# A change to a kernel

A Trainium2 kernel in Tile. Each change is traced through the code before it is run; then its result is given, and at the end why.

## The reference

~~~python
import numpy as np
import jax
import jax.numpy as jnp
def _softmax(x, axis=-1):
    return jax.nn.softmax(x, axis=axis)
def _gelu(x):
    return jax.nn.gelu(x, approximate=True)
def _silu(x):
    return jax.nn.silu(x)
def _sigmoid(x):
    return jax.nn.sigmoid(x)
def _layernorm(x, axis=-1, eps=1e-05):
    m = jnp.mean(x, axis=axis, keepdims=True)
    v = jnp.var(x, axis=axis, keepdims=True)
    return (x - m) / jnp.sqrt(v + eps)
def _scatter_add(tgt, idx, src, axis=0):
    return tgt.at[idx].add(src)
def _segment_sum(src, seg, n):
    return jax.ops.segment_sum(src, seg, n)
kernel_name = 'mk_prb_d1_jaxref_r2_11a9bf'
def setup_inputs(seed: int=0):
    np.random.seed(seed)
    _w = jnp.asarray
    def _L0_attn_setup():
        import jax, jax.numpy as jnp
        import numpy as np
        B, S, E = (2, 1024, 512)
        H, W_SIZE = (16, 128)
        D = E // H
        key = jax.random.key(seed)
        ks = jax.random.split(key, 7)
        std = 1.0 / np.sqrt(E)
        return {'x': jax.random.normal(ks[0], (B, S, E), dtype=jnp.float32), 'Wq': jax.random.normal(ks[1], (E, E), dtype=jnp.float32) * std, 'bq': jax.random.normal(ks[2], (E,), dtype=jnp.float32) * std, 'Wk': jax.random.normal(ks[3], (E, E), dtype=jnp.float32) * std, 'bk': jax.random.normal(ks[4], (E,), dtype=jnp.float32) * std, 'Wv': jax.random.normal(ks[5], (E, E), dtype=jnp.float32) * std, 'bv': jax.random.normal(ks[6], (E,), dtype=jnp.float32) * std}
    _L0_attn_in = _L0_attn_setup()
    def _L0_ffn_setup():
        import math
        import jax, jax.numpy as jnp
        import numpy as np
        CAPACITY_FACTOR = 1.25
        key = jax.random.key(seed)
        ks = jax.random.split(key, 5)
        B, S, H, F, E = (4, 2048, 512, 512, 32)
        scale_in = 1.0 / math.sqrt(H)
        scale_mid = 1.0 / math.sqrt(F)
        return {'x': jax.random.normal(ks[0], (B, S, H), dtype=jnp.float32), 'w_router': jax.random.normal(ks[1], (H, E), dtype=jnp.float32) * scale_in, 'w_gate': jax.random.normal(ks[2], (E, H, F), dtype=jnp.float32) * scale_in, 'w_up': jax.random.normal(ks[3], (E, H, F), dtype=jnp.float32) * scale_in, 'w_down': jax.random.normal(ks[4], (E, F, H), dtype=jnp.float32) * scale_mid}
    _L0_ffn_in = _L0_ffn_setup()
    _d = {'L0_attn_x': _L0_attn_in['x'], 'L0_attn_Wq': _L0_attn_in['Wq'], 'L0_attn_bq': _L0_attn_in['bq'], 'L0_attn_Wk': _L0_attn_in['Wk'], 'L0_attn_bk': _L0_attn_in['bk'], 'L0_attn_Wv': _L0_attn_in['Wv'], 'L0_attn_bv': _L0_attn_in['bv'], 'L0_ffn_w_router': _L0_ffn_in['w_router'], 'L0_ffn_w_gate': _L0_ffn_in['w_gate'], 'L0_ffn_w_up': _L0_ffn_in['w_up'], 'L0_ffn_w_down': _L0_ffn_in['w_down']}
    _x0 = _d['L0_attn_x']
    _d['L0_attn_x'] = jax.random.normal(jax.random.fold_in(jax.random.key(seed), 1), (8, 1024, 512), dtype=_x0.dtype)
    del _x0
    return _d
def reference(L0_attn_x, L0_attn_Wq, L0_attn_bq, L0_attn_Wk, L0_attn_bk, L0_attn_Wv, L0_attn_bv, L0_ffn_w_router, L0_ffn_w_gate, L0_ffn_w_up, L0_ffn_w_down):
    def _L0_attn_ref(x, Wq, bq, Wk, bk, Wv, bv):
        import jax, jax.numpy as jnp
        import numpy as np
        B, S, E = (2, 1024, 512)
        H, W_SIZE = (16, 128)
        D = E // H
        b, s, e = x.shape
        scale = jnp.float32(D) ** (-0.5)
        q = (x @ Wq.T + bq).reshape(b, H, s, D)
        k = (x @ Wk.T + bk).reshape(b, H, s, D)
        v = (x @ Wv.T + bv).reshape(b, H, s, D)
        i = jnp.arange(s)[:, None]
        j = jnp.arange(s)[None, :]
        mask = (j >= i - W_SIZE) & (j < i + W_SIZE)
        qk = jnp.einsum('bhid,bhjd->bhij', q, k)
        scores = jnp.where(mask, qk, 0.0) * scale
        probs = jax.nn.softmax(scores, axis=-1)
        out = jnp.einsum('bhij,bhjd->bhid', probs, v)
        out = out.transpose(0, 2, 1, 3).reshape(b, s, e)
        return out
    def _L0_ffn_ref(x, w_router, w_gate, w_up, w_down):
        import math
        import jax, jax.numpy as jnp
        import numpy as np
        CAPACITY_FACTOR = 1.25
        B, S, H = x.shape
        E = w_gate.shape[0]
        T = B * S
        C = int(math.ceil(CAPACITY_FACTOR * T / E))
        xt = x.reshape(T, H)
        logits = xt @ w_router
        probs = jax.nn.softmax(logits, axis=-1)
        top1 = jnp.argmax(probs, axis=-1)
        gate = jnp.take_along_axis(probs, top1[:, None], axis=1)[:, 0]
        onehot = jax.nn.one_hot(top1, E, dtype=jnp.int32)
        pos = jnp.cumsum(onehot, axis=0)[jnp.arange(T), top1] - 1
        accepted = pos < C
        slot = jnp.where(accepted, top1 * C + pos, E * C)
        buf = jnp.zeros((E * C + 1, H), dtype=x.dtype).at[slot].set(xt)
        buf = buf[:E * C].reshape(E, C, H)
        g = jnp.einsum('ech,ehf->ecf', buf, w_gate)
        u = jnp.einsum('ech,ehf->ecf', buf, w_up)
        y = jnp.einsum('ecf,efh->ech', jax.nn.silu(g) * u, w_down)
        out_tok = y.reshape(E * C, H)[jnp.clip(slot, 0, E * C - 1)]
        out_tok = jnp.where(accepted[:, None], out_tok * gate[:, None], 0.0)
        return (xt + out_tok).reshape(B, S, H)
    x = L0_attn_x
    xn = _layernorm(x, axis=-1)
    x = x + _L0_attn_ref(xn, L0_attn_Wq, L0_attn_bq, L0_attn_Wk, L0_attn_bk, L0_attn_Wv, L0_attn_bv) + _L0_ffn_ref(xn, L0_ffn_w_router, L0_ffn_w_gate, L0_ffn_w_up, L0_ffn_w_down)
    return x
_drawn_inputs = setup_inputs
def setup_inputs(seed=0):
    import zlib
    import numpy as np
    out = dict(_drawn_inputs(seed))
    spreads = {}
    factors = {'L0_attn_Wq': 2.833, 'L0_attn_bq': 8.0, 'L0_attn_bk': 8.0, 'L0_attn_bv': 8.0}
    for name, (base, spread) in spreads.items():
        noise = np.random.default_rng([zlib.crc32(name.encode()), seed]).standard_normal(out[name].shape)
        drawn = base * np.exp(spread * noise) if base else spread * noise
        out[name] = jnp.asarray(drawn.astype(out[name].dtype))
    for name, factor in factors.items():
        out[name] = (out[name] * factor).astype(out[name].dtype)
    return out
~~~

## The kernel

This version passes the check below.

~~~python
from contextlib import ExitStack
import concourse.bass as bass
import concourse.tile as tile
from concourse import mybir
from concourse.masks import make_identity
from concourse._compat import with_exitstack
F32 = mybir.dt.float32
F32R = mybir.dt.float32r
I32 = mybir.dt.int32
AF = mybir.ActivationFunctionType
ALU = mybir.AluOpType
AX = mybir.AxisListType
PSUM = bass.MemoryType.PSUM
DRAM = bass.MemoryType.DRAM
P = 128
D = 32
LN_EPS = 1e-5
FAR = float(1 << 22)
@with_exitstack
def kernel_body(
    ctx: ExitStack,
    tc: tile.TileContext,
    x: bass.AP,
    wqkv: list,
    bqk: bass.AP,
    bv: bass.AP,
    w_router: bass.AP,
    w_gate: bass.AP,
    w_up: bass.AP,
    w_down: bass.AP,
    out: bass.AP,
    B: int,
):
    nc = tc.nc
    T, E = x.shape
    S = T // B
    NE = w_router.shape[1]
    FF = w_gate.shape[2]
    NT = S // P
    KC = E // P
    FC = FF // P
    NCK = E // D
    TPB = P // NCK
    U = 512
    NU = T // U
    PU = U // P
    HS = NT // 2
    C = -(-5 * T // (4 * NE))
    QN = -(-C // P)
    QROWS = [min(P, C - q * P) for q in range(QN)]
    ROWS = P * NE * QN
    scale = D ** -0.5
    const = ctx.enter_context(tc.tile_pool(name="const", bufs=1))
    dram = ctx.enter_context(tc.tile_pool(name="dram", bufs=1, space=DRAM))
    xn_d = dram.tile([T, E], F32, name="xn_d")
    tab_d = dram.tile([ROWS, 2], I32, name="tab_d")
    ident = const.tile([P, P], F32, name="ident")
    make_identity(nc, ident)
    ones = const.tile([P, P], F32, name="ones")
    nc.gpsimd.memset(ones, 1.0)
    eps = const.tile([P, 1], F32, name="eps")
    nc.gpsimd.memset(eps, LN_EPS)
    mask = const.tile([P, 3 * P], F32, name="mask")
    nc.gpsimd.memset(mask, 1.0)
    nc.gpsimd.affine_select(
        out=mask[:, 0:P], in_=mask[:, 0:P], pattern=[[1, P]], compare_op=ALU.is_ge,
        fill=0.0, base=0, channel_multiplier=-1,
    )
    nc.gpsimd.affine_select(
        out=mask[:, 2 * P :], in_=mask[:, 2 * P :], pattern=[[-1, P]], compare_op=ALU.is_gt,
        fill=0.0, base=0, channel_multiplier=1,
    )
    tri = mask[:, 0:P]
    eid = const.tile([P, NE], F32, name="eid")
    nc.gpsimd.iota(
        eid, pattern=[[1, NE]], base=-NE, channel_multiplier=0, allow_small_or_imprecise_dtypes=True
    )
    pair = const.tile([P, B * NT, 2], I32, name="pair")
    pair_f = pair.bitcast(F32)
    nc.gpsimd.iota(pair[:, :, 0], pattern=[[P, B * NT]], base=0, channel_multiplier=1)
    row_i = const.tile([P, B * NT], I32, name="row_i")
    count = const.tile([P, NE], F32, name="count")
    nc.gpsimd.memset(count, 0.0)
    far_keys = const.tile([P, HS, 2, 2], F32, name="far_keys")
    nc.gpsimd.memset(far_keys, float(S - 3 * P))
    nc.gpsimd.memset(far_keys[:, 0, :, 0], float(S - 2 * P))
    nc.gpsimd.memset(far_keys[:, HS - 1, :, 1], float(S - 2 * P))
    tab = const.tile([P, NE * QN, 2], I32, name="tab")
    nc.gpsimd.memset(tab, 0)
    nc.gpsimd.iota(tab[:, :, 0], pattern=[[1, NE * QN]], base=T, channel_multiplier=NE * QN)
    tab_rows = tab_d.rearrange("(p r) c -> p r c", p=P)
    def load_raw(pool, w, name):
        t = pool.tile([P, KC, E], F32, tag="raw", name=f"raw_{name}")
        nc.sync.dma_start(out=t, in_=w.rearrange("(k p) f -> p k f", p=P))
        return t
    def split(pool, tag, name, raw):
        hi = pool.tile([P, KC, E], F32R, tag=f"{tag}h", name=f"{name}_h")
        lo = pool.tile([P, KC, E], F32R, tag=f"{tag}l", name=f"{name}_l")
        for h in range(2):
            ks = slice(h * KC // 2, (h + 1) * KC // 2)
            nc.scalar.copy(hi[:, ks], raw[:, ks])
            nc.vector.tensor_sub(lo[:, ks], raw[:, ks], hi[:, ks].bitcast(F32))
        return hi, lo
    with ExitStack() as ph:
        wp = ph.enter_context(tc.tile_pool(name="wqkv", bufs=1))
        xp = ph.enter_context(tc.tile_pool(name="xp", bufs=2))
        xtp = ph.enter_context(tc.tile_pool(name="xtp", bufs=1))
        stg = ph.enter_context(tc.tile_pool(name="stg", bufs=2))
        stk = ph.enter_context(tc.tile_pool(name="stk", bufs=2))
        vp = ph.enter_context(tc.tile_pool(name="vp", bufs=2))
        prob = ph.enter_context(tc.tile_pool(name="prob", bufs=2))
        ptp = ph.enter_context(tc.tile_pool(name="ptp", bufs=1))
        rout = ph.enter_context(tc.tile_pool(name="rout", bufs=1))
        small = ph.enter_context(tc.tile_pool(name="small", bufs=3))
        ps_s = ph.enter_context(tc.tile_pool(name="ps_s", bufs=3, space=PSUM))
        ps_t = ph.enter_context(tc.tile_pool(name="ps_t", bufs=2, space=PSUM))
        ps_o = ph.enter_context(tc.tile_pool(name="ps_o", bufs=1, space=PSUM))
        ps_m = ph.enter_context(tc.tile_pool(name="ps_m", bufs=2, space=PSUM))
        waiting = []
        turn = [0]
        def later(fn, turns):
            waiting.append((turn[0] + turns, fn))
        def tick():
            turn[0] += 1
            for item in [w for w in waiting if w[0] <= turn[0]]:
                waiting.remove(item)
                item[1]()
        mv_of = {}
        def load_x(b, t, name):
            xt = xp.tile([P, E], F32, tag="x", name=f"{name}_{b}_{t}")
            nc.sync.dma_start(out=xt, in_=x[b * S + t * P : b * S + (t + 1) * P, :])
            return xt
        def stats(b, tiles):
            if b not in mv_of:
                mv_of[b] = small.tile([P, NT, 2], F32, tag="mv", name=f"mv_{b}", bufs=2)
            xt = load_x(b, tiles[0], "xs")
            for t in tiles:
                nxt = load_x(b, t + 1, "xs") if t < tiles[-1] else None
                yield
                st = small.tile([P, 6], F32, tag="st", name=f"st_{b}_{t}")
                nc.vector.bn_stats(st, xt)
                nc.vector.bn_aggr(mv_of[b][:, t, :], st)
                xt = nxt
            ts = slice(tiles[0], tiles[-1] + 1)
            yield
            nc.scalar.activation(mv_of[b][:, ts, 1], mv_of[b][:, ts, 1], AF.Sqrt, bias=eps)
            yield
            nc.vector.reciprocal(mv_of[b][:, ts, 1], mv_of[b][:, ts, 1])
        def norm(b, tiles):
            mv = mv_of[b]
            xt = load_x(b, tiles[0], "xl")
            store = None
            for t in tiles:
                if store:
                    store()
                nxt = load_x(b, t + 1, "xl") if t < tiles[-1] else None
                yield
                xn = xp.tile([P, E], F32, tag="xn", name=f"xn_{b}_{t}")
                nc.vector.tensor_scalar(
                    xn, xt, mv[:, t, 0:1], mv[:, t, 1:2], ALU.subtract, ALU.mult
                )
                nc.gpsimd.tensor_add(xt, xt, xn)
                rows = slice(b * S + t * P, b * S + (t + 1) * P)
                def store(rows=rows, xn=xn, xt=xt):
                    nc.sync.dma_start(out=xn_d[rows, :], in_=xn)
                    nc.sync.dma_start(out=out[rows, :], in_=xt)
                xt = nxt
            yield
            store()
            normed[0] += len(tiles)
        normed = [0]
        def layer_norm(b, tiles):
            yield from stats(b, tiles)
            yield from norm(b, tiles)
        TR, MM = 109, 216
        def all_norms():
            for b in range(1, B):
                yield from layer_norm(b, range(NT))
        norms = all_norms()
        w_sb = []
        routes = []
        lg_of = {}
        qk_of, v_of = {}, {}
        xh = xtp.tile([P, KC, U], F32R, name="xh")
        xl = xtp.tile([P, KC, U], F32R, name="xl")
        xn_of = {}
        def load_xn(u, t):
            if u < NU:
                xn = xp.tile([P, E], F32, tag="xr", name=f"xr_{u}_{t}")
                nc.sync.dma_start(out=xn, in_=xn_d[u * U + t * P : u * U + (t + 1) * P, :])
                xn_of[u, t] = xn
        def transposes(u, t):
            if u < NU:
                xn = xn_of.pop((u, t))
                pt = ps_m.tile([P, KC, P], F32, tag="m", name=f"ptx_{u}_{t}")
                for k in range(KC):
                    nc.tensor.transpose(pt[:, k, :], xn[:, k * P : (k + 1) * P], ident)
                ts = slice(t * P, (t + 1) * P)
                nc.vector.tensor_copy(xh[:, :, ts], pt)
                nc.vector.tensor_sub(xl[:, :, ts], pt, xh[:, :, ts].bitcast(F32))
        def need(u):
            while normed[0] < (u + 1) * U // P and u < NU:
                next(norms, None)
        def project(u):
            b, n0 = u * U // S, u * U % S // P
            if u == 0:
                for t in range(PU):
                    load_xn(0, t)
                    yield 0
                    transposes(0, t)
                    yield 3 * MM
            if b not in lg_of:
                lg_of[b] = rout.tile([P, NT, NE], F32, tag="lg", name=f"lg_{b}", bufs=2)
            pl = ps_m.tile([2 * NE, U], F32, tag="m", name=f"pl_{u}")
            for k in range(KC):
                for j, r in enumerate((xh, xl)):
                    nc.tensor.matmul(
                        pl, wr_sb[:, k, :], r[:, k, :],
                        start=(k == 0 and j == 0), stop=(k == KC - 1 and j == 1),
                    )
                if k % 2:
                    yield 4 * MM
            lt = stg.tile([2 * NE, U], F32, tag="vs", name=f"lt_{u}", bufs=1)
            nc.scalar.copy(lt, pl)
            qk_of[u] = []
            for i in range(2):
                qk_d = dram.tile([2, E, U], F32, name=f"qk_{u}_{i}")
                qk_of[u].append(qk_d)
                wh, wl = w_sb[i]
                for cb in range(KC):
                    fs = slice(cb * P, (cb + 1) * P)
                    pm = ps_m.tile([P, U], F32, tag="m", name=f"pm_{u}_{i}_{cb}")
                    for k in range(KC):
                        for j, (l, r) in enumerate(((wh, xh), (wh, xl), (wl, xh))):
                            nc.tensor.matmul(
                                pm, l[:, k, fs], r[:, k, :],
                                start=(k == 0 and j == 0), stop=(k == KC - 1 and j == 2),
                            )
                        if k == KC - 1:
                            st = stg.tile([P, 2, U], F32R, tag="st", name=f"st_{u}_{i}_{cb}")
                            bias = bqk_sb[:, i, cb : cb + 1]
                            nc.vector.tensor_scalar_add(st[:, 0], pm, bias)
                            nc.vector.scalar_tensor_tensor(
                                st[:, 1], pm, bias, st[:, 0].bitcast(F32), ALU.add, ALU.subtract
                            )
                            later(lambda o=qk_d[:, fs, :].rearrange("h p t -> p h t"), s=st.bitcast(F32):
                                  nc.sync.dma_start(out=o, in_=s), 2)
                        yield 3 * MM
            pg = ps_m.tile([P, PU, 2, NE], F32, tag="m", name=f"pg_{u}")
            for t in range(PU):
                nc.tensor.transpose(
                    pg[:, t].rearrange("p h e -> p (h e)"), lt[:, t * P : (t + 1) * P],
                    ident[: 2 * NE, : 2 * NE],
                )
            lg = lg_of[b][:, n0 : n0 + PU, :]
            nc.scalar.copy(lg, pg[:, :, 1, :])
            nc.vector.tensor_tensor(lg, lg, pg[:, :, 0, :], ALU.add)
            yield 3 * MM
            need(u + 1)
            wh, wl = w_sb[2]
            v_d = dram.tile([U, E], F32, name=f"v_{u}")
            v_of[u] = v_d
            for t in range(PU):
                load_xn(u + 1, t)
                ts = slice(t * P, (t + 1) * P)
                pm = ps_m.tile([P, E], F32, tag="m", name=f"pv_{u}_{t}")
                for k in range(KC):
                    for j, (l, r) in enumerate(((xh, wh), (xh, wl), (xl, wh))):
                        nc.tensor.matmul(
                            pm, l[:, k, ts], r[:, k, :],
                            start=(k == 0 and j == 0), stop=(k == KC - 1 and j == 2),
                        )
                    if k == KC - 1:
                        vs = stg.tile([P, E], F32, tag="vs", name=f"vs_{u}_{t}", bufs=1)
                        nc.vector.tensor_tensor(vs, pm, bv_sb, ALU.add)
                        later(lambda o=v_d[ts, :], s=vs: nc.sync.dma_start(out=o, in_=s), 2)
                    yield 3 * MM
                transposes(u + 1, t)
                yield KC * TR
            if n0 + PU == NT:
                routes.append(route(b))
        def route(b):
            lg = lg_of.pop(b)
            def wide(v):
                return v.unsqueeze(2).to_broadcast([P, NT, NE])
            red = small.tile([P, NT], F32, tag="red", name=f"red_{b}")
            nc.vector.tensor_reduce(red, lg, AX.X, ALU.max)
            yield
            pr = rout.tile([P, NT, NE], F32, tag="pr", name=f"pr_{b}")
            nc.gpsimd.tensor_tensor(pr, lg, wide(red), ALU.subtract)
            yield
            nc.scalar.activation(pr, pr, AF.Exp)
            yield
            nc.vector.tensor_reduce(red, pr, AX.X, ALU.add)
            yield
            nc.vector.reciprocal(red, red)
            nc.gpsimd.tensor_tensor(pr, pr, wide(red), ALU.mult)
            yield
            gate = small.tile([P, NT], F32, tag="gate", name=f"gate_{b}")
            nc.vector.tensor_reduce(gate, pr, AX.X, ALU.max)
            cols = slice(b * NT, (b + 1) * NT)
            nc.gpsimd.tensor_copy(pair_f[:, cols, 1], gate)
            hot = rout.tile([P, NT, NE], F32, tag="hot", name=f"hot_{b}")
            eids = eid.unsqueeze(1).to_broadcast([P, NT, NE])
            yield
            nc.vector.tensor_tensor(hot, pr, wide(gate), ALU.is_equal)
            nc.gpsimd.tensor_tensor(hot, hot, eids, ALU.mult)
            yield
            top = small.tile([P, NT], F32, tag="top", name=f"top_{b}")
            nc.vector.tensor_reduce(top, hot, AX.X, ALU.min)
            yield
            nc.vector.tensor_tensor(hot, eids, wide(top), ALU.is_equal)
            yield
            before = rout.tile([P, NT, NE], F32, tag="before", name=f"before_{b}")
            nc.gpsimd.tensor_copy(before[:, 0, :], count)
            for t in range(1, NT):
                nc.gpsimd.tensor_add(before[:, t, :], before[:, t - 1, :], hot[:, t - 1, :])
            nc.gpsimd.tensor_add(count, before[:, NT - 1, :], hot[:, NT - 1, :])
            yield
            yield
            ps = ps_m.tile([P, NT, NE], F32, tag="m", name=f"pos_{b}")
            psf = ps.rearrange("p t e -> p (t e)")
            nc.tensor.matmul(psf, tri, hot.rearrange("p t e -> p (t e)"), start=True, stop=False)
            nc.tensor.matmul(psf, ones, before.rearrange("p t e -> p (t e)"), start=False, stop=True)
            nc.vector.tensor_tensor(hot, hot, ps, ALU.mult)
            yield
            pos = small.tile([P, NT], F32, tag="pos", name=f"pos_{b}")
            nc.vector.tensor_reduce(pos, hot, AX.X, ALU.add)
            yield
            nq = NE * QN
            row = small.tile([P, NT], F32, tag="row", name=f"row_{b}")
            add = small.tile([P, QN + 1, NT], F32, tag="add", name=f"add_{b}")
            for q in range(1, QN):
                nc.vector.tensor_scalar(
                    add[:, q], pos, q * P + 0.5, float(1 - P * nq), ALU.is_gt, ALU.mult
                )
            nc.vector.tensor_scalar(add[:, QN], pos, C + 0.5, FAR, ALU.is_gt, ALU.mult)
            nc.vector.tensor_scalar_mul(add[:, 0], pos, float(nq))
            nc.vector.tensor_scalar_mul(row, top, float(QN))
            yield
            for q in range(QN + 1):
                nc.gpsimd.tensor_add(row, row, add[:, q])
            nc.gpsimd.tensor_copy(row_i[:, cols], row)
            for t in range(b * NT, (b + 1) * NT):
                yield
                nc.gpsimd.indirect_dma_start(
                    out=tab_d[:, :],
                    out_offset=bass.IndirectOffsetOnAxis(ap=row_i[:, t : t + 1], axis=0),
                    in_=pair[:, t, :],
                    in_offset=None,
                    bounds_check=ROWS - 1,
                    oob_is_err=False,
                )
        class Pair:
            pass
        def g_of(s, g):
            h, t = g // 2, g % 2 * HS + s
            return h, t, max(t - 1, 0), min(t + 2, NT)
        def fetch(n):
            u, t = n // PU, n % PU
            pr = Pair()
            pr.n = n
            pr.raw = []
            for i, parts in enumerate(((0, 0, 1), (0, 1, 0))):
                raw = stk.tile([3 * D, NCK, P], F32, tag="raw", name=f"raw_{n}_{i}")
                src = qk_of[u][i][:, :, t * P : (t + 1) * P].rearrange("h (c d) t -> h d c t", d=D)
                for s, part in enumerate(parts):
                    nc.sync.dma_start(out=raw[s * D : (s + 1) * D], in_=src[part])
                pr.raw.append(raw)
            pr.v = vp.tile([P, 2 * NT, D], F32, tag="v", name=f"v_{n}", bufs=3)
            nc.sync.dma_start(
                out=pr.v,
                in_=v_of[u][t * P : (t + 1) * P, :].rearrange(
                    "(hb ti) (c d) -> (ti c) hb d", ti=TPB, d=D
                ),
            )
            return pr
        def relay(pr, piece):
            i, h = piece % 2, piece // 2
            if h == 0:
                o = stk.tile([3 * D, 2 * NT, P], F32R, tag=f"qk{i}", name=f"qk_{pr.n}_{i}")
                pr.qk.append(o)
            src = pr.raw[i].rearrange("p c (hb ti) -> p hb ti c", ti=TPB)
            dst = pr.qk[i].rearrange("p hb (ti c) -> p hb ti c", ti=TPB)
            hs = slice(h * NT, (h + 1) * NT)
            nc.vector.tensor_copy(dst[:, hs], src[:, hs])
        def far_values(pr):
            v4 = pr.v.rearrange("p (h t) d -> p t h d", h=2)
            rest = vp.tile([P, HS, 2, 2, D], F32, tag="rest", name=f"rest_{pr.n}", bufs=1)
            def r(t):
                return rest[:, t % HS, :, t // HS, :]
            add = nc.gpsimd.tensor_add
            nc.gpsimd.tensor_copy(r(NT - 3), v4[:, NT - 1])
            for t in range(NT - 4, -1, -1):
                add(r(t), r(t + 1), v4[:, t + 2])
            nc.gpsimd.tensor_copy(r(NT - 2), v4[:, 0])
            for t in range(2, NT - 2):
                add(r(t), r(t), r(NT - 2))
                add(r(NT - 2), r(NT - 2), v4[:, t - 1])
            add(r(NT - 1), r(NT - 2), v4[:, NT - 3])
            pr.rest = rest
        def far_sums(pr):
            ps = ps_m.tile([P, HS * 4 * D], F32, tag="m", name=f"psr_{pr.n}")
            nc.tensor.matmul(
                ps, ones, pr.rest.rearrange("p s h f d -> p (s h f d)"), start=True, stop=True
            )
            pr.rs = vp.tile([P, HS * 4, D], F32, tag="rs", name=f"rs_{pr.n}")
            nc.scalar.copy(pr.rs, ps.rearrange("p (a d) -> p a d", d=D))
        W3 = 3 * P
        def scores(pr, s, g):
            h, t, j0, j1 = g_of(s, g)
            w = (j1 - j0) * P
            if g == 0:
                pr.p[s] = prob.tile([P, 4, W3], F32, tag="p", name=f"p_{pr.n}_{s}", bufs=3)
                pr.mx[s] = small.tile([P, 4], F32, tag="mx", name=f"mx_{pr.n}_{s}")
            ps = ps_s.tile([P, W3], F32, tag="s", name=f"s_{pr.n}_{s}_{g}")
            nc.tensor.matmul(
                ps[:, :w], pr.qk[0][:, h * NT + t, :], pr.qk[1][:, h * NT + j0 : h * NT + j1, :],
                start=True, stop=True,
            )
            m0 = (j0 - t + 1) * P
            nc.vector.tensor_tensor_reduce(
                pr.p[s][:, g, W3 - w : W3], ps[:, :w], mask[:, m0 : m0 + w],
                scale=scale, scalar=0.0, op0=ALU.mult, op1=ALU.max,
                accum_out=pr.mx[s][:, g : g + 1],
            )
            if g == 3:
                nc.vector.tensor_scalar_mul(pr.nm[:, s * 4 : s * 4 + 4], pr.mx[s], -1.0)
        def exps(pr, s, g):
            _, _, j0, j1 = g_of(s, g)
            w = (j1 - j0) * P
            pg = pr.p[s][:, g, W3 - w : W3]
            c = slice(s * 4 + g, s * 4 + g + 1)
            nc.scalar.activation(pg, pg, AF.Exp, bias=pr.nm[:, c], accum_out=pr.den[:, c])
        PTN = [2, 3, 3, 2, 1]
        def roles(s):
            yield -1, (s - 1 if s else HS), (2 if s > 1 else s), (range(4) if s else (1, 3))
            yield 0, s, (0, 1, 1, 1)[s], range(4)
            yield 1, s + 1, 0, (range(4) if s < HS - 1 else (0, 2))
        last_filled = [NU * PU]
        def transposed(pr, s, r):
            dj, k, place, gs = list(roles(s))[r]
            if pr.pT is None:
                pr.pT = [
                    ptp.tile([P, 4, n * P], F32, tag=f"pT{i}", name=f"pT_{pr.n}_{i}")
                    for i, n in enumerate(PTN)
                ]
            pt = ps_t.tile([P, 4, P], F32, tag="t", name=f"t_{pr.n}_{s}_{r}")
            for g in gs:
                _, t, j0, j1 = g_of(s, g)
                c = W3 - (j1 - t - dj) * P
                nc.tensor.transpose(pt[:, g, :], pr.p[s][:, g, c : c + P], ident)
            g0, gd = gs[0], gs[1] - gs[0]
            o = pr.pT[k][:, g0::gd, place * P : (place + 1) * P]
            copy = nc.vector.tensor_copy if r == 1 and pr.n >= last_filled[0] else nc.scalar.copy
            copy(o, pt[:, g0::gd, :])
        def values(pr, k):
            if pr.o is None:
                pr.o = ps_o.tile([P, HS * P], F32, tag="o", name=f"o_{pr.n}")
            n = PTN[k]
            for g in range(4):
                h, half = g // 2, g % 2
                j = k + half * HS if k < HS else HS - half
                q0 = max(k - 1, 0) if k < HS else (HS - 1) * (1 - half)
                nc.tensor.matmul(
                    pr.o[g * D : (g + 1) * D, q0 * P : (q0 + n) * P],
                    pr.v[:, h * NT + j, :], pr.pT[k][:, g, :],
                    start=(k == 0), stop=(k == HS), skip_group_check=True,
                    tile_position=(0, g * D),
                )
        def finish_a(pr):
            pr.oT = vp.tile([P, HS * P], F32, tag="oT", name=f"oT_{pr.n}", bufs=1)
            nc.scalar.copy(pr.oT, pr.o)
            nc.scalar.activation(pr.em, pr.nm, AF.Exp)
            den = pr.den
            ef = small.tile([P, HS * 4], F32, tag="ef", name=f"ef_{pr.n}")
            nc.gpsimd.tensor_tensor(ef, pr.em, far_keys.rearrange("p s h f -> p (s h f)"), ALU.mult)
            nc.gpsimd.tensor_add(den, den, ef)
            wide = [P, HS * 4, D]
            nc.gpsimd.tensor_tensor(pr.rs, pr.rs, pr.em.unsqueeze(2).to_broadcast(wide), ALU.mult)
        def finish_b(pr):
            pr.rd = small.tile([P, HS * 4], F32, tag="rd", name=f"rd_{pr.n}")
            nc.vector.reciprocal(pr.rd, pr.den)
            ps = ps_m.tile([P, HS * 4, D], F32, tag="m", name=f"av_{pr.n}")
            for s in range(HS):
                nc.tensor.transpose(
                    ps[:, s * 4 : s * 4 + 4, :].rearrange("p g d -> p (g d)"),
                    pr.oT[:, s * P : (s + 1) * P], ident,
                )
            wide = [P, HS * 4, D]
            nc.vector.tensor_tensor(pr.rs, ps, pr.rs, ALU.add)
            nc.gpsimd.tensor_tensor(pr.rs, pr.rs, pr.rd.unsqueeze(2).to_broadcast(wide), ALU.mult)
            o = pr.rs.rearrange("p (a f) d -> p a f d", f=2)
            bs = pr.base.rearrange("p (f s) (h d) -> p f (s h) d", f=2, d=D)
            for f in range(2):
                nc.gpsimd.tensor_add(bs[:, f], bs[:, f], o[:, :, f, :])
            later(lambda o=pr.rows, s=pr.base: nc.sync.dma_start(out=o, in_=s), 6)
        def load_base(pr):
            n = pr.n
            b, hp = n // NT, n % NT
            pr.rows = out[b * S : (b + 1) * S, hp * 2 * D : (hp + 1) * 2 * D].rearrange(
                "(t p) d -> p t d", p=P
            )
            pr.base = vp.tile([P, NT, 2 * D], F32, tag="base", name=f"base_{n}", bufs=2)
            nc.sync.dma_start(out=pr.base, in_=pr.rows)
        first = layer_norm(0, range(PU))
        for _ in range(PU):
            next(first)
        raws = []
        for i, w in enumerate(wqkv[:2]):
            raws.append(load_raw(stk, w, i))
        for _ in first:
            tick()
        for _ in range(3):
            tick()
        bqk_sb = const.tile([P, 2, KC], F32, name="bqk_sb")
        nc.sync.dma_start(out=bqk_sb, in_=bqk)
        bv_sb = const.tile([P, E], F32, name="bv_sb")
        nc.sync.dma_start(out=bv_sb, in_=bv.unsqueeze(0).to_broadcast([P, E]))
        wr_raw = rout.tile([P, KC, NE], F32, tag="pr", name="wr_raw")
        nc.sync.dma_start(out=wr_raw, in_=w_router.rearrange("(k p) e -> p k e", p=P))
        nc.sync.dma_start(out=tab_rows, in_=tab)
        for i in range(2):
            w_sb.append(split(wp, f"w{i}", f"w{i}", raws[i]))
        w_sb.append(split(wp, "w2", "w2", load_raw(stk, wqkv[2], 2)))
        wr_sb = const.tile([P, KC, 2 * NE], F32R, name="wr_sb")
        nc.vector.tensor_copy(wr_sb[:, :, :NE], wr_raw)
        nc.vector.tensor_sub(wr_sb[:, :, NE:], wr_raw, wr_sb[:, :, :NE].bitcast(F32))
        rest_ln = layer_norm(0, range(PU, NT))
        for _ in project(0):
            tick()
            next(rest_ln, None)
        for _ in rest_ln:
            tick()
        for _ in range(4):
            tick()
        NPR = NU * PU
        steps = [(n, s) for n in range(NPR) for s in range(HS)]
        pairs = {}
        done = [0]
        def projects():
            for u in range(1, NU):
                yield from project(u)
                done[0] = u
        fill = projects()
        unit_cost = PU * KC * TR + (KC * (2 * KC + PU) + 2 + KC) * 3 * MM
        left = [unit_cost * (NU - 1)]
        credit = [0.0]
        def filled():
            ns = next(fill, None)
            tick()
            if ns is None:
                credit[0] = 0.0
                if last_filled[0] == NPR:
                    last_filled[0] = max(pairs) + 1
                return False
            credit[0] -= ns
            left[0] -= ns
            return True
        def pace(i):
            tick()
            u = done[0] + 1
            this = max(left[0] - unit_cost * (NU - 1 - u), 0.0)
            steps_u = max(HS * PU * u - 7 - i, 1)
            steps_all = max(HS * PU * (NU - 1) - 7 - i, 1)
            credit[0] += max(left[0] / steps_all, this / steps_u) / 4
            while credit[0] > 0 and filled():
                pass
        def begin(n):
            if n < NPR:
                while done[0] < n // PU:
                    filled()
                    if done[0] == n // PU:
                        for _ in range(4):
                            tick()
                pr = pairs[n] = fetch(n)
                pr.p, pr.mx = {}, {}
                pr.pT = pr.o = None
                pr.qk = []
                pr.den = small.tile([P, HS * 4], F32, tag="den", name=f"den_{n}")
                pr.nm = small.tile([P, HS * 4], F32, tag="nm", name=f"nm_{n}")
                pr.em = small.tile([P, HS * 4], F32, tag="em", name=f"em_{n}")
        def relays(n, pieces):
            if n < NPR:
                for i in pieces:
                    relay(pairs[n], i)
        def at(i):
            return pairs[steps[i][0]], steps[i][1]
        def scores_at(i, gs):
            if i < len(steps):
                for g in gs:
                    scores(*at(i), g)
        def exps_at(i, gs):
            if i < len(steps):
                for g in gs:
                    exps(*at(i), g)
        ordered = ctx.enter_context(ExitStack())
        ordered.enter_context(tc.manual_schedule())
        last = len(steps) - 1
        def values_at(i):
            for lag, sv, ks in ((1, 3, (2, 4)), (2, 3, (3,)), (1, 1, (0,)), (1, 2, (1,))):
                if 0 <= i - lag <= last and steps[i - lag][1] == sv:
                    pv, _ = at(i - lag)
                    for k in ks:
                        values(pv, k)
                    if ks == (3,):
                        finish_a(pv)
        begin(0)
        relays(0, range(4))
        begin(1)
        relays(1, range(1))
        for i in range(2):
            scores_at(i, range(4))
        exps_at(0, range(4))
        for i in range(len(steps) + 5):
            n, s = steps[min(i, last)]
            live = i <= last
            if live:
                pr, _ = at(i)
                if s == 0:
                    far_values(pr)
                if s == 2:
                    begin(n + 2)
                    load_base(pr)
                    relays(n + 1, (3,))
                scores_at(i + 2, (0,))
                pace(i)
                exps_at(i + 1, (0,))
            values_at(i)
            if not live:
                tick()
            if live:
                transposed(pr, s, 0)
                exps_at(i + 1, (1,))
                scores_at(i + 2, (1,))
                if s == 3:
                    far_sums(pr)
                pace(i)
                if s == 3:
                    relays(n + 2, (0,))
                if s < 2:
                    relays(n + 1, (1 + s,))
                transposed(pr, s, 1)
                exps_at(i + 1, (2,))
                scores_at(i + 2, (2,))
                pace(i)
                for _ in range(4 if i < 6 else i * 3 % 4 < 3):
                    next(norms, None)
                transposed(pr, s, 2)
                exps_at(i + 1, (3,))
                scores_at(i + 2, (3,))
                pace(i)
                if routes and next(routes[0], 0) == 0:
                    routes.pop(0)
            if 0 <= i - 3 <= last and steps[i - 3][1] == HS - 1:
                finish_b(pairs.pop(steps[i - 3][0]))
        for r in routes:
            for _ in r:
                tick()
        for _ in range(8):
            tick()
        ordered.close()
    with ExitStack() as ph:
        wsp = ph.enter_context(tc.tile_pool(name="wsp", bufs=2))
        gat = ph.enter_context(tc.tile_pool(name="gat", bufs=2))
        act = ph.enter_context(tc.tile_pool(name="act", bufs=2))
        ps_x = ph.enter_context(tc.tile_pool(name="ps_x", bufs=2, space=PSUM))
        ps_h = ph.enter_context(tc.tile_pool(name="ps_h", bufs=2, space=PSUM))
        ps_y = ph.enter_context(tc.tile_pool(name="ps_y", bufs=2, space=PSUM))
        slots = act.tile([P, NE * QN, 2], I32, tag="slots", name="slots", bufs=1)
        nc.sync.dma_start(out=slots, in_=tab_rows)
        gates = slots.bitcast(F32)
        near = act.tile([P, NE * QN], I32, tag="near", name="near", bufs=1)
        nc.vector.tensor_scalar_min(near, slots[:, :, 0], float(T - 1))
        def gather(e):
            tiles = []
            for name, src in (("xg", xn_d), ("bs", out)):
                t = gat.tile([P, QN, E], F32, tag=name, name=f"{name}_{e}")
                for q, n in enumerate(QROWS):
                    s = e * QN + q
                    nc.gpsimd.indirect_dma_start(
                        out=t[:n, q, :],
                        out_offset=None,
                        in_=src[:, :],
                        in_offset=bass.IndirectOffsetOnAxis(ap=near[:n, s : s + 1], axis=0),
                        bounds_check=T - 1,
                        oob_is_err=False,
                    )
                tiles.append(t)
            return tiles
        def inputs(e, xg):
            xh = act.tile([P, KC, C], F32R, tag="xh", name=f"exh_{e}")
            xl = act.tile([P, KC, C], F32R, tag="xl", name=f"exl_{e}")
            for k in range(KC):
                pt = ps_x.tile([P, C], F32, tag="x", name=f"px_{e}_{k}")
                for q, n in enumerate(QROWS):
                    nc.tensor.transpose(
                        pt[:, q * P : q * P + n], xg[:n, q, k * P : (k + 1) * P], ident[:n, :n]
                    )
                nc.scalar.copy(xh[:, k, :], pt)
                nc.vector.tensor_sub(xl[:, k, :], pt, xh[:, k, :].bitcast(F32))
            return xh, xl
        srcs = [(e, i) for e in range(NE) for i in range(3)]
        ws = (w_gate, w_up, w_down)
        raw_of, w_of = {}, {}
        def load_w(m):
            if m < len(srcs):
                e, i = srcs[m]
                raw_of[m] = load_raw(wsp, ws[i][e], f"e{e}_{i}")
        def split_w(m):
            if m < len(srcs):
                e, i = srcs[m]
                w_of[m] = split(wsp, f"ew{i}", f"ew{e}_{i}", raw_of.pop(m))
        got = {0: gather(0)}
        for m in range(3):
            load_w(m)
            split_w(m)
        load_w(3)
        load_w(4)
        xT = {0: inputs(0, got[0][0])}
        got[1] = gather(1)
        for e in range(NE):
            xh, xl = xT.pop(e)
            bs = got.pop(e)[1]
            wg, wu, wd = (w_of.pop(e * 3 + i) for i in range(3))
            hh = act.tile([P, FC, C], F32R, tag="hh", name=f"hh_{e}")
            hl = act.tile([P, FC, C], F32R, tag="hl", name=f"hl_{e}")
            for f in range(FC):
                fs = slice(f * P, (f + 1) * P)
                pgu = []
                for name, (wh, wl) in (("g", wg), ("u", wu)):
                    ps = ps_h.tile([P, C], F32, tag=name, name=f"p{name}_{e}_{f}")
                    for k in range(KC):
                        for j, (l, r) in enumerate(((wh, xh), (wh, xl), (wl, xh))):
                            nc.tensor.matmul(
                                ps, l[:, k, fs], r[:, k, :],
                                start=(k == 0 and j == 0), stop=(k == KC - 1 and j == 2),
                            )
                    pgu.append(ps)
                sg = act.tile([P, C], F32, tag="sg", name=f"sg_{e}_{f}")
                nc.scalar.activation(sg, pgu[0], AF.Silu)
                nc.vector.tensor_tensor(sg, pgu[1], sg, ALU.mult)
                nc.scalar.copy(hh[:, f, :], sg)
                nc.vector.tensor_sub(hl[:, f, :], sg, hh[:, f, :].bitcast(F32))
                if f < 3:
                    m = e * 3 + 3 + f
                    split_w(m)
                    load_w(m + 2)
            if e + 1 < NE:
                xT[e + 1] = inputs(e + 1, got[e + 1][0])
            for q, n in enumerate(QROWS):
                s = e * QN + q
                py = ps_y.tile([P, E], F32, tag="y", name=f"py_{e}_{q}")
                for f in range(FC):
                    for j, (l, r) in enumerate(((hh, wd[0]), (hh, wd[1]), (hl, wd[0]))):
                        nc.tensor.matmul(
                            py[:n, :], l[:, f, q * P : q * P + n], r[:, f, :],
                            start=(f == 0 and j == 0), stop=(f == FC - 1 and j == 2),
                        )
                yo = act.tile([P, E], F32, tag="yo", name=f"yo_{e}_{q}", bufs=QN)
                nc.vector.scalar_tensor_tensor(
                    yo[:n, :], py[:n, :], gates[:n, s, 1:2], bs[:n, q, :], ALU.mult, ALU.add
                )
                nc.gpsimd.indirect_dma_start(
                    out=out[:, :],
                    out_offset=bass.IndirectOffsetOnAxis(ap=slots[:n, s, 0:1], axis=0),
                    in_=yo[:n, :],
                    in_offset=None,
                    bounds_check=T - 1,
                    oob_is_err=False,
                )
            if e + 2 < NE:
                got[e + 2] = gather(e + 2)
def kernel(**inputs):
    import numpy as np
    import concourse.bacc as bacc
    from concourse.bass_utils import run_bass_kernel_spmd
    def given(name):
        return np.asarray(inputs["L0_" + name])
    def by_chunk(v):
        return v.reshape(-1, P).T
    x = given("attn_x")
    B, S, E = x.shape
    arrays = {
        "x": x.reshape(B * S, E),
        "wq": given("attn_Wq").T,
        "wk": given("attn_Wk").T,
        "wv": given("attn_Wv").T,
        "bqk": np.stack([by_chunk(given(f"attn_b{n}")) for n in "qk"], axis=1),
        "bv": given("attn_bv"),
        "w_router": given("ffn_w_router"),
        "w_gate": given("ffn_w_gate"),
        "w_up": given("ffn_w_up"),
        "w_down": given("ffn_w_down"),
    }
    arrays = {f"in_{n}_dram": np.ascontiguousarray(a) for n, a in arrays.items()}
    nc = bacc.Bacc("TRN2", target_bir_lowering=False, num_devices=1)
    args = [
        nc.dram_tensor(n, a.shape, mybir.dt.from_np(a.dtype), kind="ExternalInput").ap()
        for n, a in arrays.items()
    ]
    out = nc.dram_tensor("out_0_dram", (B * S, E), F32, kind="ExternalOutput").ap()
    with tile.TileContext(nc) as tc:
        kernel_body(
            tc, args[0], args[1:4], *args[4:], out, B
        )
    r = run_bass_kernel_spmd(nc, [arrays], core_ids=[0])
    return r.results[0]["out_0_dram"].reshape(B, S, E)
~~~

## The check

Each version is built for the chip and then run in the instruction-level simulator with its race detector on. The run must end, and the outputs must be finite and agree with the reference within bounds. A version can fail by a data race, a semaphore race, a deadlock, NaN or inf, wrong values, a read of memory that it has not written, or a refusal by the build. The simulator fills memory that was never written with NaN and refuses most reads of bytes that still belong to an earlier tile. Tile gives a tile its slot at its first write; tiles of one tag take their slots in the order in which the code first writes them, while other ready work may be reordered; a deadlock over slots is found when the kernel is built. The race detector takes semaphore waits and drains, with what follows from them, as order. Queue order serves between TensorE's matmuls and transposes, except in the row-tile case below; on another engine it does not order a compute instruction's write after an earlier compute instruction's read, whatever the distance. It also counts as data races, when nothing orders them, two engines on one PSUM bank and 32-partition quadrant, reads included; two matmuls from different row tiles of one tiling mode into one bank and quadrant; and two Pool instructions in which different Q7 cores both read or both write the same 16 partitions, the cores being counted from each operand's start partition. A wait on an engine's compute instruction covers its earlier compute instructions. Most reads of SBUF or PSUM bytes last written under another tensor's name are refused, padding included.

## Change 1, to the kernel above

~~~diff
--- before.py
+++ after.py
@@ -85,9 +85,6 @@
     nc.gpsimd.memset(far_keys, float(S - 3 * P))
     nc.gpsimd.memset(far_keys[:, 0, :, 0], float(S - 2 * P))
     nc.gpsimd.memset(far_keys[:, HS - 1, :, 1], float(S - 2 * P))
-    tab = const.tile([P, NE * QN, 2], I32, name="tab")
-    nc.gpsimd.memset(tab, 0)
-    nc.gpsimd.iota(tab[:, :, 0], pattern=[[1, NE * QN]], base=T, channel_multiplier=NE * QN)
     tab_rows = tab_d.rearrange("(p r) c -> p r c", p=P)
     def load_raw(pool, w, name):
         t = pool.tile([P, KC, E], F32, tag="raw", name=f"raw_{name}")
@@ -127,7 +124,7 @@
                 item[1]()
         mv_of = {}
         def load_x(b, t, name):
-            xt = xp.tile([P, E], F32, tag="x", name=f"{name}_{b}_{t}")
+            xt = xp.tile([P, E], F32, tag="x", name=f"{name}_{b}_{t}", bufs=3)
             nc.sync.dma_start(out=xt, in_=x[b * S + t * P : b * S + (t + 1) * P, :])
             return xt
         def stats(b, tiles):
@@ -244,7 +241,7 @@
                                 st[:, 1], pm, bias, st[:, 0].bitcast(F32), ALU.add, ALU.subtract
                             )
                             later(lambda o=qk_d[:, fs, :].rearrange("h p t -> p h t"), s=st.bitcast(F32):
-                                  nc.sync.dma_start(out=o, in_=s), 2)
+                                  nc.sync.dma_start(out=o, in_=s), 4)
                         yield 3 * MM
             pg = ps_m.tile([P, PU, 2, NE], F32, tag="m", name=f"pg_{u}")
             for t in range(PU):
@@ -273,7 +270,7 @@
                     if k == KC - 1:
                         vs = stg.tile([P, E], F32, tag="vs", name=f"vs_{u}_{t}", bufs=1)
                         nc.vector.tensor_tensor(vs, pm, bv_sb, ALU.add)
-                        later(lambda o=v_d[ts, :], s=vs: nc.sync.dma_start(out=o, in_=s), 2)
+                        later(lambda o=v_d[ts, :], s=vs: nc.sync.dma_start(out=o, in_=s), 4)
                     yield 3 * MM
                 transposes(u + 1, t)
                 yield KC * TR
@@ -283,7 +280,7 @@
             lg = lg_of.pop(b)
             def wide(v):
                 return v.unsqueeze(2).to_broadcast([P, NT, NE])
-            red = small.tile([P, NT], F32, tag="red", name=f"red_{b}")
+            red = small.tile([P, NT], F32, tag="red", name=f"red_{b}", bufs=1)
             nc.vector.tensor_reduce(red, lg, AX.X, ALU.max)
             yield
             pr = rout.tile([P, NT, NE], F32, tag="pr", name=f"pr_{b}")
@@ -296,7 +293,7 @@
             nc.vector.reciprocal(red, red)
             nc.gpsimd.tensor_tensor(pr, pr, wide(red), ALU.mult)
             yield
-            gate = small.tile([P, NT], F32, tag="gate", name=f"gate_{b}")
+            gate = small.tile([P, NT], F32, tag="gate", name=f"gate_{b}", bufs=1)
             nc.vector.tensor_reduce(gate, pr, AX.X, ALU.max)
             cols = slice(b * NT, (b + 1) * NT)
             nc.gpsimd.tensor_copy(pair_f[:, cols, 1], gate)
@@ -306,7 +303,7 @@
             nc.vector.tensor_tensor(hot, pr, wide(gate), ALU.is_equal)
             nc.gpsimd.tensor_tensor(hot, hot, eids, ALU.mult)
             yield
-            top = small.tile([P, NT], F32, tag="top", name=f"top_{b}")
+            top = small.tile([P, NT], F32, tag="top", name=f"top_{b}", bufs=1)
             nc.vector.tensor_reduce(top, hot, AX.X, ALU.min)
             yield
             nc.vector.tensor_tensor(hot, eids, wide(top), ALU.is_equal)
@@ -324,12 +321,12 @@
             nc.tensor.matmul(psf, ones, before.rearrange("p t e -> p (t e)"), start=False, stop=True)
             nc.vector.tensor_tensor(hot, hot, ps, ALU.mult)
             yield
-            pos = small.tile([P, NT], F32, tag="pos", name=f"pos_{b}")
+            pos = small.tile([P, NT], F32, tag="pos", name=f"pos_{b}", bufs=1)
             nc.vector.tensor_reduce(pos, hot, AX.X, ALU.add)
             yield
             nq = NE * QN
-            row = small.tile([P, NT], F32, tag="row", name=f"row_{b}")
-            add = small.tile([P, QN + 1, NT], F32, tag="add", name=f"add_{b}")
+            row = small.tile([P, NT], F32, tag="row", name=f"row_{b}", bufs=1)
+            add = small.tile([P, QN + 1, NT], F32, tag="add", name=f"add_{b}", bufs=1)
             for q in range(1, QN):
                 nc.vector.tensor_scalar(
                     add[:, q], pos, q * P + 0.5, float(1 - P * nq), ALU.is_gt, ALU.mult
@@ -494,7 +491,7 @@
             bs = pr.base.rearrange("p (f s) (h d) -> p f (s h) d", f=2, d=D)
             for f in range(2):
                 nc.gpsimd.tensor_add(bs[:, f], bs[:, f], o[:, :, f, :])
-            later(lambda o=pr.rows, s=pr.base: nc.sync.dma_start(out=o, in_=s), 6)
+            later(lambda o=pr.rows, s=pr.base: nc.sync.dma_start(out=o, in_=s), 12)
         def load_base(pr):
             n = pr.n
             b, hp = n // NT, n % NT
@@ -519,6 +516,9 @@
         nc.sync.dma_start(out=bv_sb, in_=bv.unsqueeze(0).to_broadcast([P, E]))
         wr_raw = rout.tile([P, KC, NE], F32, tag="pr", name="wr_raw")
         nc.sync.dma_start(out=wr_raw, in_=w_router.rearrange("(k p) e -> p k e", p=P))
+        tab = stg.tile([P, NE * QN, 2], I32, tag="vs", name="tab", bufs=1)
+        nc.gpsimd.memset(tab, 0)
+        nc.gpsimd.iota(tab[:, :, 0], pattern=[[1, NE * QN]], base=T, channel_multiplier=NE * QN)
         nc.sync.dma_start(out=tab_rows, in_=tab)
         for i in range(2):
             w_sb.append(split(wp, f"w{i}", f"w{i}", raws[i]))
~~~

### Trace

1. The diff, hunk by hunk.
 - `tab` leaves the `const` pool, with its memset and iota.
 - Tag "x" in `xp` goes from 2 to 3 slots.
 - The `qk_d` store is deferred 4 turns instead of 2 (tag "st", 2 slots).
 - The `v_d` store is deferred 4 turns instead of 2 (tag "vs", 1 slot).
 - `red`, `gate`, `top`, `pos`, `row` and `add` drop from 3 slots to 1 in `small`.
 - The store of `pr.base` to `out` is deferred 12 turns instead of 6 (tag "base", 2 slots).
 - `tab` now sits in `stg` under tag "vs", written just before its DMA to `tab_rows`.

2. Sizes: T=8192, B=8, S=1024, NT=8, KC=4, NU=16, PU=4, HS=4, C=320, QN=3, NE=32. Phase-one SBUF per partition, in bytes and padded to 32:
 - const without `tab`: 512+512+32+1536+128+512+256+128+64+32+2048+1024 = 6784
 - wqkv 49152; xp 6144+4096+4096 = 14336; xtp 16384; stg 8192+2048 = 10240
 - stk 16384+32768 = 49152; vp 6144+2048+4096+2048+4096 = 18432; prob 18432; ptp 11·2048 = 22528
 - rout 5120; small 128+96+160+128+96+960 = 1568

 The sum is 212128. The Trainium skill's SBUF page gives 224 KiB less 16 KiB of DMA scratch, which is about 208 KiB, so only about 700 bytes remain. Without the savings the third "x" slot would give 213472. Space closes, narrowly.

3. `tab` in "vs". It takes 96·2·4 = 768 bytes in a 2048-byte slot. The memset writes all of it and the iota rewrites column 0; both start at partition 0, so each Q7 core stays in its own partitions. The DMA reads it under its own name. The next "vs" tile is `lt_0`, written in `project(0)`, after `nc.sync.dma_start(out=tab_rows, in_=tab)` in the code. The slot is freed by that DMA. Closed.

4. "x" with 3 slots only loosens the waits. The one-slot route tags: is `red_1` written while route 0 still needs `red_0`? Only `routes[0]` is advanced, and it is popped when exhausted; the tail drains routes one after another. `pr` and `hot` already have one slot. Closed.

5. "st" at 4 turns. It is written at k=3, and each `yield` is followed by a tick: tick 1 after that yield, then k=0, 1, 2 of the next block give ticks 2, 3, 4. The store is emitted before the next "st" is written, and there are two slots anyway. Closed.

6. "vs" at 4 turns with one slot. Within a unit: the write, tick 1, the transposes' yield, tick 2, then k=0 and k=1 give ticks 3 and 4; the next write is at k=3. At the unit boundary: ticks 1 and 2 as before, then the two `pl` yields (k=1, k=3) give 3 and 4, and only the following `next` writes `lt`. That fits exactly, so no deadlock over the slot. For u=0 the `rest_ln` loop and four further ticks cover the last store.

7. Can `fetch` read `v_of[u]` before the last store is emitted? `done[0] = u` is set in the `next` that runs the first `pl` half, so the turn is R+3 after that tick. If `begin` does the filling, it adds four ticks. If `pace` does, trouble needs all three calls in the very last pace before `begin`, with no extra tick.
 - Those calls cost 648+436+864. For u=1 `begin` comes at i=10.
 - `unit_cost` is 36736, while the real unit is 35224, so the unit ends while `this` is still 1512·u.
 - With `steps_u` running 9..1 over i=0..8, `this` is about 1800 after i=8, and the roughly 576 per pace at i=9 crosses 1512 in the first pace. Later paces of i=9 tick again.
 - Later units have larger slack and end sooner.

 Closed.

8. "base" at 12 turns, middle trip. For pair n, `load_base` runs at i=4n+2 and `finish_b` at the end of i=4n+6. The slot is wanted again by `load_base` of n+2 at i=4n+10. Between them lie i=4n+7, 4n+8, 4n+9, each with four `pace` calls that start with `tick()`: 12 ticks. The test `w[0] <= turn[0]` fires the store in the fourth pace of 4n+9, before the reload. It fits exactly under `manual_schedule`, so there is no deadlock.

9. "base", last trip. There are 256 steps, `last` = 255, and the loop covers i=0..260.
 - Pair 62: `finish_b` at i=254. Ticks: four at i=255, one each at 256..260, then 8, which is 17. Fired.
 - Pair 63: `finish_b` when i-3 = 255, so i=258, after that iteration's own `tick()`. Remaining ticks: i=259, i=260, then any from routes, then `for _ in range(8)`. That is 2+8 = 10 plus the route ticks, against the 12 needed.

10. Can routes supply two ticks? Route 7 has 14 yields plus NT=8, so 22, and ends on the 23rd `next`. It is appended when `project(15)` ends. `begin(60)` at i=16·15-6 = 234 forces that at the latest, before that iteration's `next(routes[0], 0)`. Iterations 234..255 give 22 calls, which use all 22 yields; the one remaining call would end with no yield and so no tick. By the pacing it ends nearer i=223, leaving `routes` empty. Earlier routes arrive about every 32 iterations and take 23, so there is no backlog. The count stays 10.

11. Consequence. After the eight ticks comes `ordered.close()`, and nothing calls `tick()` afterwards; the entry for pair 63 stays in `waiting`. Its DMA to `pr.rows` is never emitted. Pair 63 is b=7, hp=7: rows 7168..8191, columns 448..511 of `out`. They keep `x + xn` from the norm's store, which is finite and written, and the MoE phase adds its term on top. Attention for 1024×64 elements is missing. `bv` is scaled by 8 (std about 0.35), and v plus bias averages are of that size or more, so the error is tenths or larger across 1/64 of the output. No read is unwritten, since `base_63` is merely not consumed.

12. Weighing. Space, slots and the v fetch all close, several with zero margin. The dropped final store is certain on every schedule, because the emission itself is missing while the code is being built. Nothing earlier fails. The forecast is a run that ends with finite but wrong values in the last head pair's columns.

Verdict before the run: it gives wrong values (chance of passing: 4 in 100).

### Result

The version gave wrong values.

~~~text
output 0 (8, 1024, 512): relative error 2.908e-02 (under 2e-2 is asked for); farthest at (7, 149, 498): -0.95639967918396 for 2.746349573135376
~~~

## Trying a fix

Steps 9 to 11 found this fault. The farthest point (7, 149, 498) lies in batch 7, columns 448 to 511, which belong to pair 63. Its store needs 12 turns and gets 10; the tail's `for _ in range(8)` must supply at least two more.

~~~diff
--- before.py
+++ after.py
@@ -658,5 +658,5 @@
             for _ in r:
                 tick()
-        for _ in range(8):
+        for _ in range(12):
             tick()
         ordered.close()
~~~

Pair 63 now gets two turns in the loop and 12 in the tail, 14 against 12, whether or not a route remains. The store is emitted while its pool is open and before the gathers from `out` are written. No tile or byte is added. The exact counts for tags "vs" and "base" are unchanged and did not fail in the run. A second fault hidden by smaller errors is the remaining risk, and a small one. Chance of passing: 96 in 100.

The patched version passed the check.

The pass confirms that pair 63's missing store was the only fault that the check reported. The patched version was not run on a chip. It cures the fault by emitting the DMA and keeps the whole change; `range(10)` would have sufficed. The tail stays a fixed count, to be raised with any longer delay. "The exact counts" in the forecast is wrong for "base": `filled()` adds ticks inside `pace`, so 12 is a minimum.

## Why change 1 failed

The deciding rule comes from the code: `later` only appends a closure to `waiting`, and a closure that no `tick()` calls emits no instruction. Tile can order only instructions that exist. Before the change, the delay of 6 was covered by the ten ticks left after pair 63's `finish_b`. A chip would run the failing program without that DMA and return the same kind of wrong block.

The trace in hindsight. Steps 8 and 9 undercount ticks, without harm: `pace` can also call `filled()`, which ticks before it tests for the end. At i=255, with `fill` exhausted, each `pace` ticks twice, so pair 62 gets eight ticks there and 21 in all, not four and 17; step 8's 12 is a minimum, so its store can fire before the fourth pace. Step 9 decided it: "That is 2+8 = 10 plus the route ticks, against the 12 needed". Recounted and agreeing: 212128 bytes, 35224 and 36736 for a unit, 22 route yields, at least 12 ticks between `finish_b` and the reload of "base". Step 10's end of unit 15 "nearer i=223" is an estimate, but its bound from `begin(60)` at i=234 suffices without it. The patched version leaves the space sum and the slot timings of "vs" and "base" as they were, and its pass agrees with the trace's closing of them.

To carry over. When a change lengthens the delay of work queued in a Python list, count the ticks left after the last enqueue as well as those in the steady loop; a fixed drain such as `range(8)` can silently drop the final store.
